# A change to a kernel

A Trainium2 kernel in raw Bass. Each change is traced through the code before it is run; then its result is given, and at the end why.

## The inputs

From the reference program:

~~~python
kernel_name = 'mk_seq_preln_d1_jaxref_r8_37098c'
_drawn_inputs = setup_inputs
def setup_inputs(seed: int=0):
    np.random.seed(seed)
    _w = jnp.asarray
    def _L0_attn_setup():
        import jax, jax.numpy as jnp
        import numpy as np
        D_MODEL = 128
        N_HEADS = 16
        WINDOW = 32
        SEQ = 512
        BATCH = 1
        NEG_INF = -1e+30
        key = jax.random.key(seed)
        ks = jax.random.split(key, 5)
        scale = 0.02
        inp = {'x': jax.random.normal(ks[0], (BATCH, SEQ, D_MODEL), jnp.float32)}
        for i, name in enumerate(['Wq', 'Wk', 'Wv', 'Wo']):
            inp[name] = jax.random.normal(ks[1 + i], (D_MODEL, D_MODEL), jnp.float32) * scale
        for name in ['bq', 'bk', 'bv', 'bo']:
            inp[name] = jnp.zeros((D_MODEL,), jnp.float32)
        return inp
    _L0_attn_in = _L0_attn_setup()
    def _L0_ffn_setup():
        import jax, jax.numpy as jnp
        import numpy as np
        LORA_DIM = 16
        LORA_TOKEN_INDEX = 1
        B, S, D, H = (4, 256, 128, 512)
        key = jax.random.key(seed)
        ks = jax.random.split(key, 6)
        x = jax.random.normal(ks[0], (B, S, D), dtype=jnp.float32)
        W1 = jax.random.normal(ks[1], (H, D), dtype=jnp.float32) * 0.02
        b1 = jnp.zeros((H,), dtype=jnp.float32)
        W2 = jax.random.normal(ks[2], (D, H), dtype=jnp.float32) * 0.02
        b2 = jnp.zeros((D,), dtype=jnp.float32)
        scale = jnp.asarray(0.001, dtype=jnp.float32)
        return {'x': x, 'W1': W1, 'b1': b1, 'W2': W2, 'b2': b2, 'scale': scale}
    _L0_ffn_in = _L0_ffn_setup()
    _d = {'L0_attn_x': _L0_attn_in['x'], 'L0_attn_Wq': _L0_attn_in['Wq'], 'L0_attn_bq': _L0_attn_in['bq'], 'L0_attn_Wk': _L0_attn_in['Wk'], 'L0_attn_bk': _L0_attn_in['bk'], 'L0_attn_Wv': _L0_attn_in['Wv'], 'L0_attn_bv': _L0_attn_in['bv'], 'L0_attn_Wo': _L0_attn_in['Wo'], 'L0_attn_bo': _L0_attn_in['bo'], 'L0_ffn_W1': _L0_ffn_in['W1'], 'L0_ffn_b1': _L0_ffn_in['b1'], 'L0_ffn_W2': _L0_ffn_in['W2'], 'L0_ffn_b2': _L0_ffn_in['b2'], 'L0_ffn_scale': _L0_ffn_in['scale']}
    _x0 = _d['L0_attn_x']
    _d['L0_attn_x'] = jax.random.normal(jax.random.fold_in(jax.random.key(seed), 1), (1, 2048, 128), dtype=_x0.dtype)
    del _x0
    return _d
def setup_inputs(seed=0):
    import zlib
    import numpy as np
    out = dict(_drawn_inputs(seed))
    spreads = {'L0_attn_bq': (0.0, 0.8),
     'L0_attn_bk': (0.0, 0.8),
     'L0_attn_bv': (0.0, 0.383),
     'L0_attn_bo': (0.0, 0.1),
     'L0_ffn_b1': (0.0, 0.323),
     'L0_ffn_b2': (0.0, 0.1)}
    factors = {'L0_attn_Wq': 8.0, 'L0_attn_Wk': 8.0, 'L0_attn_Wv': 6.297}
    for name, (base, spread) in spreads.items():
        noise = np.random.default_rng([zlib.crc32(name.encode()), seed]).standard_normal(out[name].shape)
        drawn = base * np.exp(spread * noise) if base else spread * noise
        out[name] = jnp.asarray(drawn.astype(out[name].dtype))
    for name, factor in factors.items():
        out[name] = (out[name] * factor).astype(out[name].dtype)
    return out
~~~

## The kernel

This version passes the check below. Parts that the changes do not touch are left out, as marked.

~~~python
from contextlib import ExitStack
import concourse.bass as bass
from concourse import mybir
from concourse.alu_op_type import AluOpType as ALU
ACT = mybir.ActivationFunctionType
F32 = mybir.dt.float32
BF16 = mybir.dt.bfloat16
U32 = mybir.dt.uint32
AX = mybir.AxisListType
P = 128
D = 128
HEADS, HD = 16, 8
GH = 4
NG = HEADS // GH
WIN = 32
CHUNK = 256
BLOCKS = CHUNK // WIN
TILES = CHUNK // P
UNITS = 4
UB = BLOCKS // UNITS
KW = CHUNK + WIN
VC = GH * HD + GH
SLOTS = 8
MASK = 6
NEG = -1e30
EPS = 1e-5
HID = 512
HC = HID // P
LORA_AT = 1
FT = 4
FC = FT * P
def block_kernel(nc, x, Wq, bq, Wk, bk, Wv, bv, Wo, bo, W1, b1, W2, b2, scale, out):
    S = x.shape[1]
    NT = S // P
    NCH = S // CHUNK
    SUPER = NCH // 2
    SU = 2 * UNITS
    NU = SUPER * SU
    NF = S // FC
    x_t = x.rearrange("a (t p) d -> p (a t) d", p=P)
    out_t = out.rearrange("a (t p) d -> p (a t) d", p=P)
    with ExitStack() as ctx:
        def sb(name, shape, dt=F32):
            return ctx.enter_context(nc.sbuf_tensor(name, shape, dt))
        def two(name, shape, dt=F32):
            return [sb(f"{name}{i}", shape, dt) for i in range(2)]
        def bank(name):
            return ctx.enter_context(nc.psum_tensor(name, [P, 512], F32))
        def sem(name):
            return ctx.enter_context(nc.semaphore(name))
        x_sb = sb("x_sb", [P, NT, D])
        x_bo = sb("x_bo", [P, NT, D])
        x1 = sb("x1", [P, NT, D])
# ... lines 54 to 57 left out
        w2T = sb("w2T", [P, HC, D])
# ... lines 59 to 82 left out
        QS = two("QS", [P, 2, NG, GH, CHUNK], BF16)
        KS = two("KS", [P, 2, NG, KW], BF16)
        V = two("V", [P, BLOCKS + 1, NG, VC])
# ... lines 86 to 93 left out
        mv2 = sb("mv2", [P, NT, 2])
        var2 = sb("var2", [P, NT])
        rstd2 = sb("rstd2", [P, NT])
        xn2 = two("xn2", [P, FT, D])
# ... lines 98 to 100 left out
        hidden = two("hidden", [P, HC, FC])
        y = two("y", [P, FT, D])
        bank_s = [bank("bank_s0"), bank("bank_s1")]
        bank_o = [bank("bank_o0"), bank("bank_o1")]
        bank_t, bank_qk, bank_v, bank_w = (bank(n) for n in ("bank_t", "bank_qk", "bank_v", "bank_w"))
        q_scr, k_scr = (
            [nc.dram_tensor(f"{n}_scr{i}", (2 * NG, GH * HD, SLOTS // 2, width), BF16).ap() for i in range(2)]
# ... lines 108 to 112 left out
        one_hot_set, q_set, slots_ps, slots_set = (
            sem(n) for n in ("one_hot_set", "q_set", "slots_ps", "slots_set"))
        wT_ps, wT_sb = sem("wT_ps"), sem("wT_sb")
        dve_ln, var1_done, rstd1_done, xn_done = (sem(n) for n in ("dve_ln", "var1_done", "rstd1_done", "xn_done"))
        xT_ps, xT_done, qk_ps, v_ps = (sem(n) for n in ("xT_ps", "xT_done", "qk_ps", "v_ps"))
        x_centred, high_done, rest_done, mid_q_done, mid_done, low_q_done, low_done, repeat_done = (
            sem(n) for n in ("x_centred", "high_done", "rest_done", "mid_q_done", "mid_done", "low_q_done", "low_done",
                             "repeat_done"))
        q_in, k_in = ([sem(f"{n}_in{i}") for i in range(2)] for n in "qk")
        stacked = [sem("stacked0"), sem("stacked1")]
        v_done, v_set, x_bo_done = sem("v_done"), sem("v_set"), sem("x_bo_done")
        s_ps, max_done, max_parts, centred_ps, probs_done, probsT_done, pv_ps = (
            sem(n) for n in ("s_ps", "max_done", "max_parts", "centred_ps", "probs_done", "probsT_done",
                             "pv_ps"))
        rden_done, att_done, attT_ps, attT_done, wo_ps, x1_done, st2_done, mv2_done = (
            sem(n) for n in ("rden_done", "att_done", "attT_ps", "attT_done", "wo_ps", "x1_done", "st2_done", "mv2_done"))
        var2_done, rstd2_done, xn2_done, x2T_ps, x2T_done = (
            sem(n) for n in ("var2_done", "rstd2_done", "xn2_done", "x2T_ps", "x2T_done"))
        x2_centred = sem("x2_centred")
        even_ps, pairs_done, update_ps, weff_done = (
            sem(n) for n in ("even_ps", "pairs_done", "update_ps", "weff_done"))
        h_ps, hidden_done, y_ps, x1b_done, y_done = (
            sem(n) for n in ("h_ps", "hidden_done", "y_ps", "x1b_done", "y_done"))
        stored = [sem("stored0"), sem("stored1")]
        N_FIRST, N_W = 7, 6
        STACKS = (1 + GH) * 16
        def ge(eng, s, value):
            if not isinstance(value, int) or value > 0:
                eng.wait_ge(s, value)
        def by_query(bank_):
            return bank_[:, 0:CHUNK].rearrange("p (n q) -> p q n", q=WIN)
        def high_half(t):
            return t[:].bitcast(BF16)[:, 1::2]
        def turns(eng, body):
            body(0)
            with eng.Fori(1, SUPER - 1) as turn:
                body(turn)
            body(SUPER - 1)
        def bank_h(f, c):
            return ([bank_qk, bank_v] if f == 0 else bank_o)[c] if c < 2 else bank_s[c - 2]
        def is_last(turn):
            return isinstance(turn, int) and turn == SUPER - 1
        def projects(turn, b):
            return not is_last(turn) and not (isinstance(turn, int) and turn == 0 and b == 0)
        block = ctx.enter_context(nc.Block())
        @block.sync
        def _(sp):
            sp.dma_start(x_sb[:, 0:TILES], x_t[:, 0:TILES]).then_inc(x_first, 16)
            for dst, src in ((bias_rows[0:1], bq.unsqueeze(0)), (bias_rows[1:2], bk.unsqueeze(0)),
                             (bias_rows[2:3], bv.unsqueeze(0)), (bias_rows[3:], b1.rearrange("(c p) -> c p", p=P)),
                             (wq[:], Wq), (wk[:], Wk), (wv[:], Wv)):
                sp.dma_start(dst, src).then_inc(w_first, 16)
            sp.dma_start(x_sb[:, TILES:2 * TILES], x_t[:, TILES:2 * TILES]).then_inc(x_second, 16)
            sp.dma_start(x_sb[:, 2 * TILES:], x_t[:, 2 * TILES:]).then_inc(x_rest, 16)
            for dst, src in ((w1[:], W1.rearrange("(c p) d -> p c d", p=P)), (w2[:], W2), (wo[:], Wo),
                             (bo_row[:], bo.partition_broadcast(P)), (b2_row[:], b2.partition_broadcast(P)),
                             (scale_c[:], scale.partition_broadcast(P))):
                sp.dma_start(dst, src).then_inc(w_in, 16)
            def restack(turn, b):
                c = 2 * turn + b
                if isinstance(turn, int) and turn == 0:
                    sp.wait_ge(slots_set, 2 + 2 * b)
                sp.wait_ge(repeat_done, c + 1)
                for low, scr, slots, done in ((low_q_done, q_scr[b], q_parts[b], q_in[b]),
                                              (low_done, k_scr[b], k_parts[b], k_in[b])):
                    sp.wait_ge(low, c + 1)
                    sp.dma_start(scr.rearrange("(o g) r c t -> (g r) o (c t)", o=2),
                                 slots[:].rearrange("p (o c) t -> p o (c t)", o=2)).then_inc(done, 16)
                if isinstance(turn, int) and turn == 0:
                    sp.wait_ge(q_set, 2 + b)
                    if b == 1:
                        sp.wait_ge(zeroed_pool, 1)
                ge(sp, s_ps, UNITS * (c - 1))
                sp.wait_ge(q_in[b], 16 * turn + 16)
                for hh in range(GH):
                    sp.dma_start(QS[b][hh * WIN:(hh + 1) * WIN].rearrange("p o g h t -> p (o g) h t")[:, :, hh, :],
                                 q_scr[b].rearrange("n (h r) c t -> h (r c) n t", h=GH)[hh]).then_inc(stacked[b], 16)
                sp.wait_ge(k_in[b], 16 * turn + 16)
                sp.dma_start(KS[b][:].rearrange("p o g t -> p (o g) t"),
                             k_scr[b].rearrange("n r c t -> (r c) n t")).then_inc(stacked[b], 16)
            for b in range(2):
                restack(0, b)
            with sp.Fori(1, SUPER) as turn:
                for b in range(2):
                    restack(turn, b)
            for f in range(NF):
                sp.wait_ge(y_done, f + 1)
                sp.dma_start(out_t[:, f * FT:(f + 1) * FT], y[f % 2][:]).then_inc(stored[f % 2], 16)
            for b in range(2):
                sp.wait_ge(stored[b], 16 * NF // 2)
        @block.gpsimd
        def _(pool):
            def ln1_rstd(n, t0, t1):
                pool.wait_ge(var1_done, n)
                nc.gpsimd.tensor_tensor(rstd1[:, t0:t1], var1[:, t0:t1], half[:, t0:t1], ALU.pow).then_inc(rstd1_done, 1)
            def ln1_norm(c, b):
                tiles = bass.ds(TILES * c, TILES)
                mean, rstd = (col.to_broadcast([P, TILES, D]) for col in (mv1[:, tiles, 0:1], rstd1[:, tiles].unsqueeze(2)))
                nc.gpsimd.tensor_tensor(xn[b][:], x_sb[:, tiles], mean, ALU.subtract).then_inc(x_centred, 1)
                pool.wait_ge(x_centred, c - 2)
                n = nc.gpsimd.tensor_tensor(xn[b][:], xn[b][:], rstd, ALU.mult)
                n.then_inc(xn_done, 1)
            def low_parts(turn, b):
                c = 2 * turn + b
                pool.wait_ge(mid_q_done, c + 1)
                nc.gpsimd.tensor_tensor(q_parts[b][:, 5], rest[:, 0], q_parts[b][:, 0],
                                        ALU.subtract).then_inc(low_q_done, 1)
                pool.wait_ge(mid_done, c + 1)
                nc.gpsimd.tensor_tensor(k_parts[b][:, 4, WIN:], rest[:, 1], k_parts[b][:, 0, WIN:],
                                        ALU.subtract).then_inc(low_done, 1)
            def add_bo(t0, t1):
                nc.gpsimd.tensor_tensor(x_bo[:, t0:t1], x_sb[:, t0:t1],
                                        bo_row[:].unsqueeze(1).to_broadcast([P, t1 - t0, D]),
                                        ALU.add).then_inc(x_bo_done, 1)
            nc.gpsimd.memset(ones[:], 1.0).then_inc(zeroed, 1)
            pool.wait_ge(zeroed, 1)
# ... lines 229 to 254 left out
            def set_v(b):
                nc.gpsimd.memset(V[b][:], 0.0).then_inc(zeroed, 1)
                pool.wait_ge(zeroed, 7 + b)
                for hh in range(GH):
                    ge(pool, v_set, GH * b + hh)
                    nc.gpsimd.memset(V[b][hh * WIN:(hh + 1) * WIN, :, :, GH * HD + hh:GH * HD + hh + 1],
                                     1.0).then_inc(v_set, 1)
                pool.wait_ge(v_set, GH * (b + 1))
# ... lines 263 to 288 left out
            def ln2_rstd(f):
                i0, i1 = f * FT, (f + 1) * FT
                pool.wait_ge(var2_done, f + 1)
                nc.gpsimd.tensor_tensor(rstd2[:, i0:i1], var2[:, i0:i1], half[:, i0:i1], ALU.pow).then_inc(rstd2_done, 1)
            def ln2_norm(f):
                pool.wait_ge(rstd2_done, f + 1)
                ge(pool, x2T_ps, f - 1)
                if f == 2:
                    pool.wait_ge(update_ps, 1)
                rows, x2 = slice(FT * f, FT * (f + 1)), xn2[f % 2]
                mean, rstd = (col.to_broadcast([P, FT, D]) for col in (mv2[:, rows, 0:1], rstd2[:, rows].unsqueeze(2)))
                nc.gpsimd.tensor_tensor(x2[:], x1[:, rows], mean, ALU.subtract).then_inc(x2_centred, 1)
                pool.wait_ge(x2_centred, f)
                nc.gpsimd.tensor_tensor(x2[:], x2[:], rstd, ALU.mult).then_inc(xn2_done, 1)
            def add_b2(f):
                i0, i1 = f * FT, (f + 1) * FT
                nc.gpsimd.tensor_tensor(x_bo[:, i0:i1], x1[:, i0:i1],
                                        b2_row[:].unsqueeze(1).to_broadcast([P, FT, D]),
                                        ALU.add).then_inc(x1b_done, 1)
            for f in range(NF):
                ln2_rstd(f)
# ... lines 310 to 313 left out
        def _(pe):
            def turn_weights():
                pe.wait_ge(w_in, 16 * N_W)
                pe.wait_ge(slots_set, 4)
                for c in range(HC):
                    nc.tensor.transpose(bank_o[0][:, c * P:(c + 1) * P], w1[:, c], ident[:])
                for c in range(HC):
                    mm = nc.tensor.transpose(bank_o[1][:, c * P:(c + 1) * P], w2[:, c * P:(c + 1) * P], ident[:])
                mm.then_inc(wT_ps, 1)
            def turn_x(c, b):
                pe.wait_ge(xn_done, c + 1)
                ge(pe, xT_done, c)
                for t in range(TILES):
                    mm = nc.tensor.transpose(bank_t[:, t * P:(t + 1) * P], xn[b][:, t], ident[:])
                mm.then_inc(xT_ps, 1)
            def project(c, b):
                pe.wait_ge(xT_done, c + 1)
                ge(pe, rest_done, c)
                nc.tensor.matmul(bank_qk[:, 0:CHUNK], wq[:], xT[b][:], start=True, stop=True)
                nc.tensor.matmul(bank_qk[:, CHUNK:], wk[:], xT[b][:], start=True, stop=True).then_inc(qk_ps, 1)
            def project_v(c, b):
                ge(pe, v_done, c)
                for t in range(TILES):
                    mm = nc.tensor.matmul(bank_v[:, t * D:(t + 1) * D], xT[b][:, t * P:(t + 1) * P], wv[:],
                                          start=True, stop=True)
                mm.then_inc(v_ps, 1)
            def mask_slots():
                pe.wait_ge(consts, 8)
                one_hot_cols = ident_bf[0:2 * WIN, 0:2 * WIN].rearrange("p (e q) -> p q e", e=2).unsqueeze(2)
                band_cols = band[:].unsqueeze(1)
                for s in range(2):
# ... lines 345 to 348 left out
                    mm = nc.tensor.matmul(bank_o[1][:, s * CHUNK:(s + 1) * CHUNK].rearrange(
                        "p (n e q) -> p n e q", q=WIN, e=2), pick_rows,
                        band_cols.to_broadcast([2 * WIN, BLOCKS // 2, 2, WIN]), start=True, stop=True)
                mm.then_inc(slots_ps, 1)
            def scores(turn, s):
                k, b, u = SU * turn + s, s // UNITS, s % UNITS
# ... lines 355 to 357 left out
                for i in range(UB):
                    j = UB * u + i
                    for g in range(NG):
                        dst = bank_s[s % 2][:, (i * NG + g) * 2 * WIN:(i * NG + g + 1) * 2 * WIN]
                        for o in range(2):
                            mm = nc.tensor.matmul(dst, QS[b][:, o, g].rearrange("p h t -> p (h t)")[:, j::BLOCKS],
                                                  KS[b][:, o, g, j * WIN:(j + 2) * WIN],
                                                  start=(i == 0 and g == 0 and o == 0), stop=False,
                                                  skip_group_check=True)
                mm.then_inc(s_ps, 1)
            def centre(turn, s):
                k = SU * turn + s
                pe.wait_ge(max_parts, k + 1)
                for part, last in ((high_half(negmax[s % 2]), False), (negmax_low[s % 2][:], True)):
                    mm = nc.tensor.matmul(bank_s[s % 2][:].rearrange("p (a k) -> p a k", k=2 * WIN), ident_bf[:],
                                          part.unsqueeze(2).to_broadcast([P, UB * NG, 2 * WIN]),
                                          start=False, stop=last, skip_group_check=True)
                mm.then_inc(centred_ps, 1)
            def values(turn, s):
                k, b, u = SU * turn + s, s // UNITS, s % UNITS
# ... lines 378 to 384 left out
                pe.wait_ge(probsT_done, k + 1)
                o = bank_o[(s // 2) % 2]
                for i in range(UB):
                    j = UB * u + i
                    q = j % (P // WIN)
                    for g in range(NG):
                        for w in range(2):
                            mm = nc.tensor.matmul(o[q * WIN:(q + 1) * WIN, g * VC:(g + 1) * VC],
                                                  probsT[s % 2][:, i, g, w, :], V[b][:, j + w, g, :],
                                                  start=(w == 0), stop=(w == 1))
                mm.then_inc(pv_ps, 1)
            def turn_x2(f):
                pe.wait_ge(xn2_done, f + 1)
                ge(pe, x2T_done, f)
                for t in range(FT):
                    mm = nc.tensor.transpose(bank_t[:, t * P:(t + 1) * P], xn2[f % 2][:, t], ident[:])
                mm.then_inc(x2T_ps, 1)
            bank_y = [bank_qk, bank_v]
            def up(f, c):
                pe.wait_ge(x2T_done, f + 1)
                if f == 0:
                    pe.wait_ge(*((weff_done, 2) if c < 2 else (probs_done, NU - 3 + c)))
                elif f == 1 and c < 2:
                    pe.wait_ge(att_done, NT - 1 + c)
                else:
                    pe.wait_ge(hidden_done, HC * (f - 1) + c + 1)
                nc.tensor.matmul(bank_h(f, c)[:], w1T[:, c * P:(c + 1) * P], x2T[f % 2][:],
                                 start=True, stop=True).then_inc(h_ps, 1)
            def even_tokens():
                nc.tensor.matmul(bank_qk[:, 0:D], shift[:], xn2[0][:, 0], start=True, stop=True).then_inc(even_ps, 1)
            def weight_update():
                pe.wait_ge(pairs_done, 2 * HC)
                pe.wait_ge(v_done, NCH)
                nc.tensor.matmul(bank_v[:], xn2[0][:, 0], pair1[:].rearrange("p t d -> p (t d)"),
                                 start=True, stop=True)
                nc.tensor.matmul(bank_qk[:], xn2[0][:, 0], pair2[:].rearrange("p c t i -> p (c t i)"),
                                 start=True, stop=True).then_inc(update_ps, 1)
            def turn_att(tile, odd):
                pe.wait_ge(att_done, tile + 1)
                ge(pe, x1_done, tile)
                nc.tensor.transpose(bank_w[:, 0:P], att[odd][:], ident[:]).then_inc(attT_ps, 1)
            def out_proj(tile):
                pe.wait_ge(attT_done, tile + 1)
                nc.tensor.matmul(bank_w[:, P:2 * P], attT[:], wo[:], start=True, stop=True).then_inc(wo_ps, 1)
            def step(turn, s, last):
                b, u = s // UNITS, s % UNITS
                first = isinstance(turn, int) and turn == 0
                p1 = projects(turn, b)
                tiles = SU // 2
                if not (first and s < 1) and s < SU + 1:
                    centre(turn if s >= 1 else turn - 1, (s - 1) % SU)
                if not (first and s < 3) and s < SU + 3:
                    values(turn if s >= 3 else turn - 1, (s - 3) % SU)
                if s % 2 == 1 and not (first and s < 7):
                    out_proj(tiles * turn + (s - 7) // 2)
                if s % 2 == 0 and not (first and s < 6) and s < SU + 5:
                    turn_att(tiles * turn + (s - 6) // 2, (s - 6) // 2 % 2)
                if s < SU:
                    c = 2 * turn + b
                    if p1 and u == 0:
                        turn_x(c + 2, b)
                if s < SU and p1 and u == 1:
                    project(c + 2, b)
                if s + 1 < SU:
                    scores(turn, s + 1)
                elif s + 1 == SU and not last:
                    scores(turn + 1, 0)
                if s < SU:
                    if not (last and b == 1) and u == 2:
                        project_v(c + 1, 1 - b)
                if last and s == 2:
                    turn_x2(0)
                    even_tokens()
                if last and s == 5:
                    weight_update()
                if last and s in (7, 8, 9, 10):
                    up(0, s - 7)
                if last and s == 7:
                    turn_x2(1)
                if last and s in (11, 12):
                    up(1, s - 11)
            mask_slots()
            turn_x(0, 0)
            pe.wait_ge(w_first, 16 * N_FIRST)
            nc.tensor.transpose(bank_v[:, 0:3 + HC], bias_rows[:], ident[0:3 + HC, 0:3 + HC]).then_inc(bias_ps, 1)
            project(0, 0)
            turn_x(1, 1)
# ... lines 472 to 474 left out
            turn_x(2, 0)
            project(2, 0)
            turn_weights()
            def body(turn):
                for s in range(SU):
                    step(turn, s, is_last(turn))
            scores(0, 0)
            turns(pe, body)
            for s in range(SU, SU + 6):
                step(SUPER - 1, s, True)
            def down(f):
                pe.wait_ge(hidden_done, HC * (f + 1))
                ge(pe, y_done, f - 1)
                for t in range(FT):
                    for c in range(HC):
                        mm = nc.tensor.matmul(bank_y[f % 2][:, t * D:(t + 1) * D],
                                              hidden[f % 2][:, c, t * P:(t + 1) * P], w2T[:, c],
                                              start=(c == 0), stop=(c == HC - 1))
                mm.then_inc(y_ps, 1)
            for f in range(1, NF + 1):
                if f < NF:
                    for c in range(2 if f == 1 else 0, HC):
                        up(f, c)
                if f + 1 < NF:
                    turn_x2(f + 1)
                down(f - 1)
        @block.scalar
        def _(act):
            def ident_act(dst, src, **kw):
                return nc.scalar.activation(dst, src, ACT.Identity, **kw)
            def copy_xT(c, b):
                act.wait_ge(xT_ps, c + 1)
                ge(act, v_ps, c - 1)
                ident_act(xT[b][:], bank_t[:, 0:CHUNK]).then_inc(xT_done, 1)
            def high(turn, b):
                c = 2 * turn + b
                act.wait_ge(qk_ps, c + 1)
                if not (isinstance(turn, int) and turn == 0):
                    act.wait_ge(q_in[b], 16 * turn)
                    act.wait_ge(k_in[b], 16 * turn)
                ge(act, repeat_done, c)
                ident_act(q_parts[b][:, 2].rearrange("p (q n) -> p q n", q=WIN), by_query(bank_qk), bias=bqc)
                ident_act(k_parts[b][:, 1, WIN:], bank_qk[:, CHUNK:], bias=bkc).then_inc(high_done, 1)
            def middle(c, b):
                act.wait_ge(rest_done, c + 1)
                ident_act(q_parts[b][:, 0:2], rest[:, 0:1].to_broadcast([P, 2, CHUNK])).then_inc(mid_q_done, 1)
                ident_act(k_parts[b][:, 0:3:2, WIN:], rest[:, 1:2].to_broadcast([P, 2, CHUNK])).then_inc(mid_done, 1)
            def spread_v(turn, b, half_):
                c = 2 * turn + b
                if half_ == 0:
                    act.wait_ge(v_ps, c + 1)
                    ge(act, pv_ps, UNITS * (c - 1))
                    if isinstance(turn, int) and turn == 0:
                        act.wait_ge(v_set, GH * (b + 1))
                    if not (isinstance(turn, int) and turn == 0 and b == 0):
                        act.wait_ge(v_done, c)
                        ident_act(V[b][:, 0], V[1 - b][:, BLOCKS])
                blocks = P // WIN
# ... lines 533 to 540 left out
            def token_pairs(layer, pairs):
                act.wait_ge(even_ps, 1)
                for t in range(HC):
                    out, src = ((pairs[:, t], bank_qk[:, 0:D]) if layer == 0 else
                                (pairs[:, :, t], bank_qk[:, 0:D].rearrange("p (i c) -> p c i", c=HC)))
                    i = layer * HC + t
                    ident_act(out, src, scale=pick[:, i:i + 1]).then_inc(pairs_done, 1)
            def softmax_exp(turn, s):
                k = SU * turn + s
                act.wait_ge(centred_ps, k + 1)
                ge(act, probsT_done, k - 1)
                nc.scalar.activation(probs[s % 2][:], bank_s[s % 2][:], ACT.Exp,
                                     scale=float(HD) ** -0.5).then_inc(probs_done, 1)
            def copy_attT(tile):
                act.wait_ge(attT_ps, tile + 1)
                ge(act, wo_ps, tile)
                ident_act(attT[:], bank_w[:, 0:P], bias=bvc).then_inc(attT_done, 1)
            def set_slots(b):
                ident_act(q_parts[b][:, MASK:], bank_o[0][:].rearrange("p (s t) -> p s t", s=2)).then_inc(slots_set, 1)
                ident_act(k_parts[b][:, MASK:, WIN:],
                          bank_o[1][:].rearrange("p (s t) -> p s t", s=2)).then_inc(slots_set, 1)
            act.wait_ge(slots_ps, 1)
            set_slots(0)
            copy_xT(0, 0)
            act.wait_ge(bias_ps, 1)
            ident_act(bias_cols[:], bank_v[:, 0:3 + HC]).then_inc(bias_done, 1)
            act.wait_ge(bias_done, 1)
            high(0, 0)
            copy_xT(1, 1)
# ... lines 570 to 576 left out
            middle(2, 0)
            def step(turn, s, last):
                b, u = s // UNITS, s % UNITS
                first = isinstance(turn, int) and turn == 0
                p1 = projects(turn, b)
                if s < SU:
                    c = 2 * turn + b
                    if p1 and u == 1:
                        copy_xT(c + 2, b)
                    if not (first and s == 0):
                        softmax_exp(turn if s >= 1 else turn - 1, (s - 1) % SU)
                    if p1 and u == 1:
                        high(turn + 1, b)
                elif s == SU:
                    softmax_exp(turn, SU - 1)
                if s % 2 == 0 and not (first and s < 6):
                    copy_attT((SU // 2) * turn + (s - 6) // 2)
                if first and s == 1:
                    act.wait_ge(wT_ps, 1)
                    ident_act(w1T[:], bank_o[0][:]).then_inc(wT_sb, 1)
                    ident_act(w2T[:].rearrange("p c o -> p (c o)"), bank_o[1][:]).then_inc(wT_sb, 1)
                if first and s == 2:
                    spread_v(0, 0, 1)
                if s < SU:
                    if p1 and u == 2:
                        middle(c + 2, b)
                    if not (last and b == 1) and u == 3:
                        spread_v(turn if b == 0 else turn + 1, 1 - b, 0)
                    if not (first and b == 0) and u == 0:
                        spread_v(turn, b, 1)
                    if last and s == 3:
                        token_pairs(0, pair1)
                    if last and s == 4:
                        token_pairs(1, pair2)
            def body(turn):
                for s in range(SU):
                    step(turn, s, is_last(turn))
            turns(act, body)
            def gelu(f, c):
                act.wait_ge(h_ps, HC * f + c + 1)
                nc.scalar.activation(hidden[f % 2][:, c], bank_h(f, c)[:], ACT.Gelu,
                                     bias=b1c[:, c:c + 1]).then_inc(hidden_done, 1)
            for s in range(SU, SU + 5):
                step(SUPER - 1, s, True)
                if s < SU + HC:
                    gelu(0, s - SU)
            for f in range(1, NF):
                ge(act, y_ps, f - 1)
                for c in range(HC):
                    gelu(f, c)
        @block.vector
        def _(dve):
            def set_one_hot():
                dve.wait_ge(consts, 2)
                for s in range(2):
                    cols = one_hot[:].rearrange("p (q s n e) -> p s q n e", s=2, n=BLOCKS // 2, e=2)[:, s]
                    rows = ident_bf[:].rearrange("p (e q c) -> p c q e", e=2, c=SLOTS // 2)[:, 2 + s]
                    nc.vector.tensor_copy(cols, rows.unsqueeze(2).to_broadcast(
                        [P, WIN // 2, BLOCKS // 2, 2])).then_inc(one_hot_set, 1)
            def set_q(b):
                nc.vector.tensor_copy(QS[b][:, 1].rearrange("p g h t -> p (g h) t"),
                                      one_hot[:].unsqueeze(1).to_broadcast([P, NG * GH, CHUNK])).then_inc(q_set, 1)
            def ln1_var(t0, t1):
                for t in range(t0, t1):
                    nc.vector.bn_stats(stats1[:, t], x_sb[:, t]).then_inc(dve_ln, 1)
                dve.wait_ge(dve_ln, t0 + t1)
                for t in range(t0, t1):
                    nc.vector.bn_aggr(mv1[:, t], stats1[:, t]).then_inc(dve_ln, 1)
                dve.wait_ge(dve_ln, 2 * t1)
                nc.vector.tensor_scalar(var1[:, t0:t1], mv1[:, t0:t1, 1], EPS, None, ALU.add).then_inc(var1_done, 1)
            def ln1_norm(c, b):
                ge(dve, xT_ps, c - 1)
                for t in range(TILES):
                    i = TILES * c + t
                    n = nc.vector.tensor_scalar(xn[b][:, t], x_sb[:, i], mv1[:, i, 0:1],
                                                rstd1[:, bass.ds(i, 1)], ALU.subtract, ALU.mult)
                n.then_inc(xn_done, 1)
            def split_rest(c, b):
                dve.wait_ge(high_done, c + 1)
                ge(dve, low_done, c)
                nc.vector.scalar_tensor_tensor(rest[:, 0].rearrange("p (q n) -> p q n", q=WIN), by_query(bank_qk), bqc,
                                               q_parts[b][:, 2].rearrange("p (q n) -> p q n", q=WIN),
                                               ALU.add, ALU.subtract)
                nc.vector.scalar_tensor_tensor(rest[:, 1], bank_qk[:, CHUNK:], bkc, k_parts[b][:, 1, WIN:],
                                               ALU.add, ALU.subtract).then_inc(rest_done, 1)
            def repeat_high(c, b):
                nc.vector.tensor_copy(q_parts[b][:, 3:5], q_parts[b][:, 2:3].to_broadcast([P, 2, CHUNK]))
                rep = nc.vector.tensor_copy(k_parts[b][:, 3:6:2, WIN:],
                                            k_parts[b][:, 1:2, WIN:].to_broadcast([P, 2, CHUNK]))
                if not (isinstance(c, int) and c == 0):
                    rep = nc.vector.tensor_copy(k_parts[b][:, :, 0:WIN], k_parts[1 - b][:, :, CHUNK:KW])
                rep.then_inc(repeat_done, 1)
            def row_max(turn, s):
                k = SU * turn + s
                dve.wait_ge(s_ps, k + 1)
                ge(dve, centred_ps, k - 1)
                nc.vector.tensor_reduce(negmax[s % 2][:], bank_s[s % 2][:].rearrange("p (a k) -> p a k", k=2 * WIN),
                                        AX.X, ALU.max, negate=True).then_inc(max_done, 1)
            def split_max(turn, s):
                dve.wait_ge(max_done, SU * turn + s + 1)
                nc.vector.tensor_tensor(negmax_low[s % 2][:], negmax[s % 2][:], high_half(negmax[s % 2]),
                                        ALU.subtract).then_inc(max_parts, 1)
            def turn_probs(turn, s):
                k = SU * turn + s
                dve.wait_ge(probs_done, k + 1)
                ge(dve, pv_ps, k - 1)
                nc.vector.transpose(probsT[s % 2][:].rearrange("p i g w q -> p (i g w q)"),
                                    probs[s % 2][:]).then_inc(probsT_done, 1)
            def heads_out(odd):
                return bank_o[odd][:, 0:NG * VC].rearrange("p (g c) -> p g c", g=NG)
            def denominators(tile, odd):
                dve.wait_ge(pv_ps, 2 * tile + 2)
                ge(dve, att_done, tile)
                nc.vector.reciprocal(rden[:], heads_out(odd)[:, :, GH * HD:]).then_inc(rden_done, 1)
            def normalise(tile, odd):
                dve.wait_ge(rden_done, tile + 1)
                ge(dve, attT_ps, tile - 1)
                nc.vector.tensor_tensor(att[odd][:].rearrange("p (g h d) -> p g h d", g=NG, h=GH),
                                        heads_out(odd)[:, :, 0:GH * HD].rearrange("p g (h d) -> p g h d", h=GH),
                                        rden[:].unsqueeze(3).to_broadcast([P, NG, GH, HD]),
                                        ALU.mult).then_inc(att_done, 1)
            def residual(tile):
                dve.wait_ge(wo_ps, tile + 1)
                dve.wait_ge(x_bo_done, 1 if isinstance(tile, int) and tile == 0 else 3)
                nc.vector.tensor_tensor(x1[:, tile], bank_w[:, P:2 * P], x_bo[:, tile], ALU.add).then_inc(x1_done, 1)
            def ln2_var(f):
                i0, i1 = f * FT, (f + 1) * FT
                dve.wait_ge(st2_done, i1)
                for i in range(i0, i1):
                    nc.vector.bn_aggr(mv2[:, i], stats2[:, i]).then_inc(mv2_done, 1)
                dve.wait_ge(mv2_done, i1)
                nc.vector.tensor_scalar(var2[:, i0:i1], mv2[:, i0:i1, 1], EPS, None, ALU.add).then_inc(var2_done, 1)
            def ln2_norm(f):
                dve.wait_ge(rstd2_done, f + 1)
                for t in range(FT):
                    i = FT * f + t
                    n = nc.vector.tensor_scalar(xn2[f % 2][:, t], x1[:, i], mv2[:, i, 0:1], rstd2[:, i:i + 1],
                                                ALU.subtract, ALU.mult)
                n.then_inc(xn2_done, 1)
            def copy_x2T(f):
                dve.wait_ge(x2T_ps, f + 1)
                ge(dve, h_ps, HC * (f - 1))
                nc.vector.tensor_copy(x2T[f % 2][:], bank_t[:]).then_inc(x2T_done, 1)
            def update_weights():
                dve.wait_ge(update_ps, 1)
                nc.vector.scalar_tensor_tensor(w1T[:], bank_v[:], scale_c[:], w1T[:], ALU.mult,
                                               ALU.add).then_inc(weff_done, 1)
                w2T_flat = w2T[:].rearrange("p c o -> p (c o)")
                nc.vector.scalar_tensor_tensor(w2T_flat, bank_qk[:], scale_c[:], w2T_flat, ALU.mult,
                                               ALU.add).then_inc(weff_done, 1)
            nc.vector.memset(QS[0][:, 0].rearrange("p g h t -> p (g h t)").bitcast(U32), 0).then_inc(q_set, 1)
            dve.wait_ge(x_first, 16)
            ln1_var(0, TILES)
            set_one_hot()
            dve.wait_ge(rstd1_done, 1)
            ln1_norm(0, 0)
            dve.wait_ge(x_second, 16)
            ln1_var(TILES, 2 * TILES)
            dve.wait_ge(one_hot_set, 2)
            set_q(0)
# ... lines 737 to 752 left out
            def step(turn, s, last):
                b, u = s // UNITS, s % UNITS
                first = isinstance(turn, int) and turn == 0
                p1 = projects(turn, b)
                tiles = SU // 2
                tile = tiles * turn + s // 2 - 4
                rows = s % 2 == 0 and not first
                out_tile = tiles * turn + (s - 5) // 2
                outs = s % 2 == 1 and not (first and s < 5) and s < SU + 4
                if rows:
                    dve.wait_ge(x1_done, tile + 1)
                if s < SU:
                    row_max(turn, s)
                if rows:
                    nc.vector.bn_stats(stats2[:, tile] if isinstance(tile, int) else stats2[:, bass.ds(tile, 1)],
                                       x1[:, tile]).then_inc(st2_done, 1)
                if outs:
                    denominators(out_tile, (s - 5) // 2 % 2)
                if s < SU:
                    split_max(turn, s)
                if s < SU and p1 and u == 2:
                    split_rest(2 * turn + b + 2, b)
                if not (first and s < 2) and s < SU + 2:
                    turn_probs(turn if s >= 2 else turn - 1, (s - 2) % SU)
                if outs:
                    normalise(out_tile, (s - 5) // 2 % 2)
                if s % 2 == 1 and not (first and s < 7):
                    residual(tiles * turn + (s - 7) // 2)
                if last and s in (0, 3):
                    ln2_var(s // 3)
                if last and s == 1:
                    ln2_norm(0)
                if last and s == 2:
                    copy_x2T(0)
                if last and s == 6:
                    update_weights()
                if last and s == 9:
                    copy_x2T(1)
                    ln2_var(2)
                if s < SU and p1 and u == 2:
                    repeat_high(2 * turn + b + 2, b)
            def body(turn):
                for s in range(SU):
                    step(turn, s, is_last(turn))
            turns(dve, body)
            for s in range(SU, SU + 7):
                step(SUPER - 1, s, True)
            ln2_var(3)
            copy_x2T(2)
            bank_y = [bank_qk, bank_v]
            for f in range(NF):
                dve.wait_ge(x1b_done, f + 1)
                dve.wait_ge(y_ps, f + 1)
                ge(dve, stored[f % 2], 16 * (f // 2))
                nc.vector.tensor_tensor(y[f % 2][:].rearrange("p t d -> p (t d)"), bank_y[f % 2][:],
                                        x_bo[:, f * FT:(f + 1) * FT].rearrange("p t d -> p (t d)"),
                                        ALU.add).then_inc(y_done, 1)
                if f == 0:
                    copy_x2T(3)
_INS = ["L0_attn_x", "L0_attn_Wq", "L0_attn_bq", "L0_attn_Wk", "L0_attn_bk", "L0_attn_Wv", "L0_attn_bv",
        "L0_attn_Wo", "L0_attn_bo", "L0_ffn_W1", "L0_ffn_b1", "L0_ffn_W2", "L0_ffn_b2", "L0_ffn_scale"]
def kernel(**inputs):
    import numpy as _np
    import concourse.bacc as _bacc
    from concourse import mybir as _mybir
    from concourse.bass_utils import run_bass_kernel_spmd as _run
    nc = _bacc.Bacc("TRN2", target_bir_lowering=False, num_devices=1)
    arrays, args = {}, []
    for name in _INS:
# ... lines 822 to 825 left out
        args.append(nc.dram_tensor(f"in_{name}_dram", a.shape, _mybir.dt.from_np(a.dtype), kind="ExternalInput").ap())
    shape = inputs["L0_attn_x"].shape
    args.append(nc.dram_tensor("out_0_dram", shape, F32, kind="ExternalOutput").ap())
# ... lines 829 to 832 left out
~~~

## The check

Each version is built for the chip and then run in the instruction-level simulator with its race detector on. The run must end, and the outputs must be finite and agree with the reference within bounds. A version can fail by a data race, a semaphore race, a deadlock, NaN or inf, wrong values, a read of memory that it has not written, or a refusal by the build. The simulator fills memory that was never written with NaN and refuses most reads of bytes that still belong to an earlier tile. The race detector takes semaphore waits and drains, with what follows from them, as order. Queue order serves between TensorE's matmuls and transposes, except in the row-tile case below; on another engine it does not order a compute instruction's write after an earlier compute instruction's read, whatever the distance. It also counts as data races, when nothing orders them, two engines on one PSUM bank and 32-partition quadrant, reads included; two matmuls from different row tiles of one tiling mode into one bank and quadrant; and two Pool instructions in which different Q7 cores both read or both write the same 16 partitions, the cores being counted from each operand's start partition. A wait on an engine's compute instruction covers its earlier compute instructions. Most reads of SBUF or PSUM bytes last written under another tensor's name are refused, padding included.

## Change 1, to the kernel above

~~~diff
--- before.py
+++ after.py
@@ -150,6 +150,8 @@
             body(SUPER - 1)
         def bank_h(f, c):
             return ([bank_qk, bank_v] if f == 0 else bank_o)[c] if c < 2 else bank_s[c - 2]
+        PIECES = [(f, 0, FT, (bank_qk, bank_v)[f % 2]) for f in range(NF - 1)] + [
+            (NF - 1, 0, FT // 2, (bank_qk, bank_v)[(NF - 1) % 2]), (NF - 1, FT // 2, FT, bank_t)]
         def is_last(turn):
             return isinstance(turn, int) and turn == SUPER - 1
         def projects(turn, b):
@@ -195,11 +197,11 @@
             with sp.Fori(1, SUPER) as turn:
                 for b in range(2):
                     restack(turn, b)
-            for f in range(NF):
-                sp.wait_ge(y_done, f + 1)
-                sp.dma_start(out_t[:, f * FT:(f + 1) * FT], y[f % 2][:]).then_inc(stored[f % 2], 16)
+            for n, (f, t0, t1, _) in enumerate(PIECES):
+                sp.wait_ge(y_done, n + 1)
+                sp.dma_start(out_t[:, f * FT + t0:f * FT + t1], y[f % 2][:, t0:t1]).then_inc(stored[f % 2], 16)
             for b in range(2):
-                sp.wait_ge(stored[b], 16 * NF // 2)
+                sp.wait_ge(stored[b], 16 * sum(f % 2 == b for f, *_ in PIECES))
         @block.gpsimd
         def _(pool):
             def ln1_rstd(n, t0, t1):
@@ -399,7 +401,6 @@
                 for t in range(FT):
                     mm = nc.tensor.transpose(bank_t[:, t * P:(t + 1) * P], xn2[f % 2][:, t], ident[:])
                 mm.then_inc(x2T_ps, 1)
-            bank_y = [bank_qk, bank_v]
             def up(f, c):
                 pe.wait_ge(x2T_done, f + 1)
                 if f == 0:
@@ -485,12 +486,17 @@
             def down(f):
                 pe.wait_ge(hidden_done, HC * (f + 1))
                 ge(pe, y_done, f - 1)
-                for t in range(FT):
-                    for c in range(HC):
-                        mm = nc.tensor.matmul(bank_y[f % 2][:, t * D:(t + 1) * D],
-                                              hidden[f % 2][:, c, t * P:(t + 1) * P], w2T[:, c],
-                                              start=(c == 0), stop=(c == HC - 1))
-                mm.then_inc(y_ps, 1)
+                for chunk, t0, t1, bank_y in PIECES:
+                    if chunk != f:
+                        continue
+                    if bank_y is bank_t:
+                        pe.wait_ge(x2T_done, NF)
+                    for t in range(t0, t1):
+                        for c in range(HC):
+                            mm = nc.tensor.matmul(bank_y[:, t * D:(t + 1) * D],
+                                                  hidden[f % 2][:, c, t * P:(t + 1) * P], w2T[:, c],
+                                                  start=(c == 0), stop=(c == HC - 1))
+                    mm.then_inc(y_ps, 1)
             for f in range(1, NF + 1):
                 if f < NF:
                     for c in range(2 if f == 1 else 0, HC):
@@ -774,10 +780,10 @@
                     split_rest(2 * turn + b + 2, b)
                 if not (first and s < 2) and s < SU + 2:
                     turn_probs(turn if s >= 2 else turn - 1, (s - 2) % SU)
+                if s % 2 == 1 and not (first and s < 7):
+                    residual(tiles * turn + (s - 7) // 2)
                 if outs:
                     normalise(out_tile, (s - 5) // 2 % 2)
-                if s % 2 == 1 and not (first and s < 7):
-                    residual(tiles * turn + (s - 7) // 2)
                 if last and s in (0, 3):
                     ln2_var(s // 3)
                 if last and s == 1:
@@ -799,13 +805,13 @@
                 step(SUPER - 1, s, True)
             ln2_var(3)
             copy_x2T(2)
-            bank_y = [bank_qk, bank_v]
-            for f in range(NF):
+            for n, (f, t0, t1, bank_y) in enumerate(PIECES):
                 dve.wait_ge(x1b_done, f + 1)
-                dve.wait_ge(y_ps, f + 1)
+                dve.wait_ge(y_ps, n + 1)
                 ge(dve, stored[f % 2], 16 * (f // 2))
-                nc.vector.tensor_tensor(y[f % 2][:].rearrange("p t d -> p (t d)"), bank_y[f % 2][:],
-                                        x_bo[:, f * FT:(f + 1) * FT].rearrange("p t d -> p (t d)"),
+                nc.vector.tensor_tensor(y[f % 2][:, t0:t1].rearrange("p t d -> p (t d)"),
+                                        bank_y[:, t0 * D:t1 * D],
+                                        x_bo[:, f * FT + t0:f * FT + t1].rearrange("p t d -> p (t d)"),
                                         ALU.add).then_inc(y_done, 1)
                 if f == 0:
                     copy_x2T(3)
~~~

### Trace

1. The hunks in order.
   - Shared code: a new list `PIECES` of `(f, t0, t1, bank)`, using `bank_qk`, `bank_v` and `bank_t`.
   - SP: one store per piece, with new slices of `out_t` and `y`, waits on `y_done` of `n + 1`, and final totals on `stored`.
   - PE: the local `bank_y` list goes. `down` loops over pieces, adds a wait on `x2T_done` before `bank_t`, and increments `y_ps` once per piece.
   - DVE step: `residual` moves in front of `normalise`.
   - DVE tail: one add per piece, waiting on `y_ps` of `n + 1`.

2. Sizes. S = 2048, so NT = 16, NCH = 8, SUPER = 4, SU = 8, NU = 32 and NF = 4. `PIECES` is (0,0,4,qk), (1,0,4,v), (2,0,4,qk), (3,0,2,v), (3,2,4,bank_t). `bank_t` and `NF` are both bound before the list is built. The five pieces cover every tile of every chunk once.

3. SP stores. For n = 3, `out_t[:, 12:14]` takes `y[1][:, 0:2]`. For n = 4, `out_t[:, 14:16]` takes `y[1][:, 2:4]`. Both sides are [128, 2, 128]. The waits need `y_done` 1 to 5, and DVE makes five increments. The final totals are 16·2 = 32 on `stored[0]` (f = 0, 2) and 16·3 = 48 on `stored[1]` (f = 1, 3, 3), which are exactly the increments made.

4. Can two DMAs in flight on `stored[1]` fool a wait? The Trainium skill page on DMA warns that a partial count may mix the completions of two DMAs. The DMA of n = 1 is alone on `stored[1]` until DVE passes `ge(dve, stored[f % 2], 16 * (f // 2))` with 16 at n = 3. Only then does DVE give `y_done` 4, which lets SP issue n = 3. So 16 can come only from n = 1. At n = 4 the same wait asks for 16 again, which was met before either new DMA existed. The stores of n = 3 and n = 4 may overlap, but the only later wait is 48, the sum of all three.

5. Does the add of n = 4 write `y[1]` while the DMA of n = 3 reads it? The add writes tiles 2 to 3 and the DMA reads tiles 0 to 1, so the bytes are disjoint. The older reader of tiles 2 to 3 is the DMA of n = 1, whose full 16 was awaited at n = 3 on this engine. Closed by the disjoint slices and that wait.

6. PE tail. The sequence is up(1,2..3), turn_x2(2), down(0), up(2,*), turn_x2(3), down(1), up(3,*), down(2), down(3). `y_ps` becomes 1, 2, 3, then 4 and 5 inside down(3). ACT waits `y_ps` f - 1, at most 2 for f = 3, and this still means down(1) has finished reading `hidden[1]`. The extra increment comes after every such threshold.

7. Banks for down. down(2) writes `bank_qk` after `y_done` 1, the read by n = 0. down(3) writes `bank_v` after `y_done` 2, the read by n = 1. The earlier gelu readers of those banks at f = 0 are covered by `hidden_done` 4 and above. While PE writes `bank_t` for n = 4, DVE may read `bank_v` for n = 3 or `bank_qk` for n = 2; those are different banks.

8. Is `bank_t` free? Its last transposes are turn_x2(3), read by `copy_x2T(3)`, which increments `x2T_done` to 4. `pe.wait_ge(x2T_done, NF)` asks for exactly 4 before the first matmul into it. No turn_x2 follows. ACT's `copy_xT` readers lie before the projections and so before these transposes. DVE reads the new result only at `y_ps` 5.

9. Does that wait hang? `copy_x2T(3)` follows n = 0 on DVE and needs `x2T_ps` 4 and `h_ps` 8. n = 0 needs `y_ps` 1 from down(0). turn_x2(3) is issued before down(1) and waits `x2T_done` 3, from `copy_x2T(2)` in front of the loop. up(3) already needs `x2T_done` 4, so the new wait adds no cycle.

10. Accumulation. Each t in a bank runs c = 0..3 with start at 0 and stop at 3, and no other group is open in `bank_t`. By the PSUM page of the Trainium skill, a first matmul clears bits and not data, so finished columns survive. The columns used, 256 to 511, match `bank_y[:, t0 * D:t1 * D]` for t0 = 2 and t1 = 4.

11. The DVE add has one PSUM input, 256 fp32 elements against `x_bo` of tiles 12:14 or 14:16, and an output of 256. `x1b_done` 4 holds for both pieces. The operands are legal and every byte has a writer.

12. The reorder: could `residual` in front of `normalise` close a cycle? With global steps, residual(T) runs at 2T+7 and now stands before normalise(T+1). It needs `wo_ps` T+1 from out_proj(T), at PE step 2T+7. That needs `attT_done` T+1 from ACT step 2T+6, after turn_att(T) at PE step 2T+6. turn_att(T) needs `att_done` T+1 from normalise(T) at DVE step 2T+5 and `x1_done` T from residual(T-1), also at 2T+5. In front of out_proj(T) on PE stand centre(2T+6), fed by split_max at DVE step 2T+6, and values(2T+4), whose probsT comes from DVE step 2T+6. normalise(T+1) is needed first by turn_att(T+1) at PE step 2T+8. No cycle in a middle trip.

13. Ends of the reorder. First: residual(0) at step 7 goes before normalise(1), and out_proj(0) needs only normalise(0) of step 5. Last: at step 11 residual(14) goes before normalise(15). PE step 11 issues out_proj(14) before `up(1, 0)`, which waits `att_done` 15, from step 9. `up(1, 1)` at PE step 12 needs 16, from DVE step 11. weight_update and the `weff_done` waits depend on steps up to 6. Nothing hangs.

14. Did any reader lean on `x1_done` covering the normalise before it? turn_att names both `att_done` and `x1_done`, and the bn_stats wait on `x1_done` concerns only x1. The waits in `values` on `bank_o` are left out. For unit 2T+4 the read to be covered is normalise(T), and turn_att(T), earlier on PE, waits `att_done` T+1 itself. That closes it through a printed line.

15. `bank_w`. residual(T) reads columns 128:256. The next PE writer, turn_att(T+1), waits `x1_done` T+1. ACT's copy_attT(T) is finished by `attT_done` T+1 before out_proj(T), and copy_attT(T+1) follows turn_att(T+1). rden is untouched by residual, and normalise still waits `rden_done`. The left-out Pool lines hold the later `x_bo_done` increments; no printed Pool wait asks for `att_done`.

16. Forecast. No fault was found. The riskiest new access is the write of the last half chunk into `bank_t` after its transposes were read by DVE. `pe.wait_ge(x2T_done, NF)` orders it. Second is the shared count on `stored[1]`, held exact by the total of 48. The version is expected to pass.

Verdict before the run: it passes the check (chance of passing: 94 in 100).

### Result

The version passed the check.

## Why change 1 passed

A near version failed with a data race:

~~~text
PsumBankConflict: PSUM bank conflict (core 0): DVE READ(bank_qk) and the earlier PE WRITE(bank_qk) both use PSUM bank 5, partitions 0-31, and nothing orders them: the earlier instruction is PE instruction #1220 and engine DVE is only synchronized with PE instructions through #1212.
Prior Instruction I-1527 :  PE Matmult out=[dt.float32@bank_qk_set+384:[[512, 128], [1, 128]]] in=[dt.float32@w2T_set+384:[[512, 128], [1, 128]], dt.float32@hidden0_set+1920:[[2048, 128], [1, 128]]] start_tensor_calc=False stop_tensor_calc=True tile_size=(128, 128) tile_position=(0, 0)  update:S[y_ps]++1
[cut]
~~~

From that version to this one (the hunks that bear on the fault; 8 others are left out):

~~~diff
--- before.py
+++ after.py
@@ -30,5 +30,4 @@
 FT = 4
 FC = FT * P
-YT = FT // 2
 def block_kernel(nc, x, Wq, bq, Wk, bk, Wv, bv, Wo, bo, W1, b1, W2, b2, scale, out):
     S = x.shape[1]
@@ -151,5 +150,7 @@
             body(SUPER - 1)
         def bank_h(f, c):
-            return ([bank_v, bank_qk] if f == 0 else bank_o)[c] if c < 2 else bank_s[c - 2]
+            return ([bank_qk, bank_v] if f == 0 else bank_o)[c] if c < 2 else bank_s[c - 2]
+        PIECES = [(f, 0, FT, (bank_qk, bank_v)[f % 2]) for f in range(NF - 1)] + [
+            (NF - 1, 0, FT // 2, (bank_qk, bank_v)[(NF - 1) % 2]), (NF - 1, FT // 2, FT, bank_t)]
         def is_last(turn):
             return isinstance(turn, int) and turn == SUPER - 1
@@ -490,12 +486,16 @@
             def down(f):
                 pe.wait_ge(hidden_done, HC * (f + 1))
-                ge(pe, y_done, (f - 1) * FT // YT)
-                for t in range(FT):
-                    for c in range(HC):
-                        mm = nc.tensor.matmul(bank_y[f % 2][:, t * D:(t + 1) * D],
-                                              hidden[f % 2][:, c, t * P:(t + 1) * P], w2T[:, c],
-                                              start=(c == 0), stop=(c == HC - 1))
-                    if t % YT == YT - 1:
-                        mm.then_inc(y_ps, 1)
+                ge(pe, y_done, f - 1)
+                for chunk, t0, t1, bank_y in PIECES:
+                    if chunk != f:
+                        continue
+                    if bank_y is bank_t:
+                        pe.wait_ge(x2T_done, NF)
+                    for t in range(t0, t1):
+                        for c in range(HC):
+                            mm = nc.tensor.matmul(bank_y[:, t * D:(t + 1) * D],
+                                                  hidden[f % 2][:, c, t * P:(t + 1) * P], w2T[:, c],
+                                                  start=(c == 0), stop=(c == HC - 1))
+                    mm.then_inc(y_ps, 1)
             for f in range(1, NF + 1):
                 if f < NF:
@@ -808,15 +806,12 @@
             ln2_var(3)
             copy_x2T(2)
-            bank_y = [bank_qk, bank_v]
-            for f in range(NF):
+            for n, (f, t0, t1, bank_y) in enumerate(PIECES):
                 dve.wait_ge(x1b_done, f + 1)
-                ge(dve, stored[f % 2], 16 * (f // 2) * FT // YT)
-                for t in range(0, FT, YT):
-                    i = f * FT + t
-                    dve.wait_ge(y_ps, i // YT + 1)
-                    nc.vector.tensor_tensor(y[f % 2][:, t:t + YT].rearrange("p t d -> p (t d)"),
-                                            bank_y[f % 2][:, t * D:(t + YT) * D],
-                                            x_bo[:, i:i + YT].rearrange("p t d -> p (t d)"),
-                                            ALU.add).then_inc(y_done, 1)
+                dve.wait_ge(y_ps, n + 1)
+                ge(dve, stored[f % 2], 16 * (f // 2))
+                nc.vector.tensor_tensor(y[f % 2][:, t0:t1].rearrange("p t d -> p (t d)"),
+                                        bank_y[:, t0 * D:t1 * D],
+                                        x_bo[:, f * FT + t0:f * FT + t1].rearrange("p t d -> p (t d)"),
+                                        ALU.add).then_inc(y_done, 1)
                 if f == 0:
                     copy_x2T(3)
~~~

The danger is splitting a chunk inside one bank so that its first half is added while PE still computes the second. The near version split every chunk this way, each inside one bank; the message, with `bank_qk` and `hidden0`, names an even chunk. With `YT = FT // 2`, `down` incremented `y_ps` after t = 1, and DVE read `bank_y[f % 2][:, t * D:(t + YT) * D]` while the matmuls for t = 2 and 3 wrote the same bank.

The message fits exactly. PE #1220 writes `bank_qk` at +384 (t = 3) with `stop_tensor_calc=True`, while DVE is synchronized only through #1212. That is eight matmuls earlier, two tiles of four, at the first half's increment. The columns are disjoint, but the PSUM page and the message both judge by bank and partition quadrant, so disjoint columns do not help.

In this version no chunk is handed over in halves from one bank, and successive `PIECES` entries use different banks. Chunks 0 to 2 stay whole. Chunk 3 puts tiles 0 to 1 in `bank_v` and tiles 2 to 3 in `bank_t`, with `y_ps` incremented after each piece. After `dve.wait_ge(y_ps, n + 1)`, PE has no write left in that piece's bank until a wait on `y_done`. Before PE takes `bank_t`, `pe.wait_ge(x2T_done, NF)` requires `copy_x2T(3)` to have read it.

On a chip. No chip run of this version is shown, and a pass in the simulator leaves that open.

The trace in hindsight. The forecast was right. Steps 7 and 8 decided it: step 7 separates the bank PE writes from those DVE may read, and step 8 orders the reuse of `bank_t` with the fourth `x2T_done`. Step 7 did not spell out that a half read within one bank would conflict, which is the near version's fault. Step 14 touched left-out waits in `values` but closed through `turn_att`; step 15 noted left-out Pool lines for `x_bo_done`. The pass settles, for the simulator, the doubts about those unprinted waits and about a cycle from moving `residual` ahead of `normalise`.

To carry over. When a PSUM result is handed over in pieces for earlier evacuation, check that each piece's completion increment comes after the last write to its whole bank and quadrant, that PE waits for that piece's reader before it writes that bank and quadrant again, or that the remaining pieces go to another bank whose earlier readers are awaited.
